# A change to a kernel

A Trainium2 kernel in raw Bass. Each change is traced through the code before it is run; then its result is given, and at the end why.

## The inputs

From the reference program:

~~~python
kernel_name = 'mk_flamingo_gated_d2_seqx_r8_c0c386'
~~~

The reference program's inputs, by name, type and shape:

~~~text
x: float32 [4, 256, 256]
ctx_512: float32 [4, 256, 64]
g_xattn: float32 [2]
g_ffn: float32 [2]
L0_xattn_W_k: float32 [64, 64]
L0_xattn_b_k: float32 [64]
L0_xattn_ln_gamma: float32 [256]
L0_xattn_ln_beta: float32 [256]
L0_ffn_weight: float32 [256, 256]
L0_ffn_scale: float32 [256]
L0_ffn_expert_masks: float32 [32, 256, 256]
L0_ffn_router_w: float32 [32, 256]
L1_xattn_Wq: float32 [64, 64]
L1_xattn_Wk: float32 [64, 64]
L1_xattn_gamma_raw: float32 []
L1_ffn_gate_w: float32 [64, 256]
L1_ffn_gu_w: float32 [64, 128, 256]
L1_ffn_dp_w: float32 [64, 256, 64]
L1_ffn_sh_gate_w: float32 [64, 256]
L1_ffn_sh_up_w: float32 [64, 256]
L1_ffn_sh_down_w: float32 [256, 64]
L1_ffn_sh_gate1_w: float32 [1, 256]
~~~

## The kernel

This version passes the check below. Parts that the changes do not touch are left out, as marked.

~~~python
from contextlib import ExitStack
import concourse.bass as bass
from concourse import mybir
ALU = mybir.AluOpType
ACT = mybir.ActivationFunctionType
F32 = mybir.dt.float32
F16 = mybir.dt.float16
U32 = mybir.dt.uint32
I32 = mybir.dt.int32
AX_X = mybir.AxisListType.X
P = 128
B, S, D = 4, 256, 256
DC = 64
T = B * S // P
HT = T // 2
HN = HT * P
C = D // P
# ... lines 18 to 24 left out
PAIRS = E1 // 2
# ... lines 26 to 35 left out
        self.engine, self.sem, self.n = engine, sem, 0
# ... lines 37 to 40 left out
    def need(self, step):
        self.engine.wait_ge(self.sem, step)
def flamingo_block(nc, x, ctx_t, g_xattn, g_ffn, wk_t, b_k, ln_gamma, ln_beta, w0_t, scale0, masks_t,
                   router_t, wq1_t, wk1_t, gamma_raw, gate_t, gu_t, dp_t, shg_t, shu_t, shd_t, shgate_t, out):
    with ExitStack() as stack:
        def sb(name, shape, dt=F32):
            return stack.enter_context(nc.sbuf_tensor(name, shape, dt))
        def sem(name):
            return stack.enter_context(nc.semaphore(name))
        X = sb("X", [P, T, D])
        XN = sb("XN", [P, T, D])
        Z = sb("Z", [P, T, D])
        SIM = sb("SIM", [P, T, S])
# ... lines 54 to 61 left out
        kvc_t = arena[0:DC, 4096:6144].bitcast(F32)
# ... lines 63 to 77 left out
        kv_t = early[0:DC, 1024:2048]
# ... lines 79 to 83 left out
        x16 = late[:, 0:4096].rearrange("p (h s c n) -> p h s c n", h=2, s=2, c=C)
        w_rows = early[:, 2048:4096].rearrange("p (s n) -> p s n", s=WS)
        w_t = early[0:E1 + 1, 4096:5120].rearrange("p (h n) -> p h n", h=2)
        xn_t = sb("xn_t", [P, 2, C, 2 * P])
# ... lines 88 to 90 left out
        ident = sb("ident", [P, P])
# ... lines 92 to 105 left out
        k_sum = sb("k_sum", [DC, B])
# ... lines 107 to 115 left out
        tg = sb("tg", [P, 5])
        k_mix = sb("k_mix", [P, 4])
# ... lines 118 to 147 left out
        bank = [stack.enter_context(nc.psum_tensor(f"bank{j}", [P, 512], F32)) for j in range(8)]
        ps_kv = [bank[3], bank[4]]
# ... lines 150 to 162 left out
        ps_sym = [bank[1], bank[2]], [bank[1], bank[2]]
# ... lines 164 to 166 left out
        ps_x3t = [bank[0], bank[7]], [bank[2], bank[1]]
        ps_xr = [bank[1], bank[3], bank[1], bank[7]]
        ps_down = [bank[0], bank[7]]
        ps_first = [bank[1], bank[2]]
# ... lines 171 to 180 left out
        gates_done = sem("gates_done")
        var_ready, rstd_ready = sem("var_ready"), sem("rstd_ready")
        mask_ready = sem("mask_ready")
        proj_ready, proj_copied = sem("proj_ready"), sem("proj_copied")
        kvc_ready, gram_ready, gram_copied = sem("kvc_ready"), sem("gram_ready"), sem("gram_copied")
# ... lines 186 to 205 left out
        th_ready, adj_ready, sym_ready = sem("th_ready"), sem("adj_ready"), sem("sym_ready")
        hi_ready, lo_ready = sem("hi_ready"), sem("lo_ready")
        xn3_ready, x3t_ready, x3t_copied = sem("xn3_ready"), sem("x3t_ready"), sem("x3t_copied")
        x16hi_ready, x16_ready = sem("x16hi_ready"), sem("x16_ready")
        logits1_ready, top_ready, exp1_ready = sem("logits1_ready"), sem("top_ready"), sem("exp1_ready")
# ... lines 211 to 214 left out
        silu_ready, gated_ready, inter_ready = sem("silu_ready"), sem("gated_ready"), sem("inter_ready")
        ihi_ready, ilo_ready, ilo1_ready = sem("ihi_ready"), sem("ilo_ready"), sem("ilo1_ready")
        down_ready, first_ready = sem("down_ready"), sem("first_ready")
# ... lines 218 to 224 stand in the diff
        gu_d = gu_t.rearrange("(c p) q n -> p c q n", p=P)
        dp_d = dp_t.rearrange("(q p) n -> p q n", p=P)
        stage_gu = [stage[:, s, 0:512].rearrange("p (c n) -> p c n", c=C) for s in range(2)]
# ... lines 228 to 235 left out
        def _(sp):
            def load_row(dst, src, signal):
                sp.dma_start(dst, src.rearrange("(a d) -> a d", a=1).to_broadcast([P, src.shape[0]])
# ... lines 239 to 252 left out
            sp.dma_start(wk_sb[0:DC, :], wk_t).then_inc(attn_in, 16)
            sp.dma_start(wk_sb[DC:DC + 1, :], b_k.rearrange("(a d) -> a d", a=1)).then_inc(attn_in, 16)
# ... lines 255 to 269 left out
            sp.dma_start(rows_v, zero[:, None, :].to_broadcast([P, ROWS, 2 * D])).then_inc(zero_out, 16)
# ... lines 271 to 285 left out
            def load_weights(h, n, s):
                if isinstance(n, int) and n % NS == 0:
                    for e in range(2):
                        sp.dma_start(w_rows[e * I1 // 2:(e + 1) * I1 // 2, s, :],
                                     w_d[h, E1:E1 + 1, :].to_broadcast([I1 // 2, HN])).then_inc(w_in[s], 16)
# ... lines 291 to 321 left out
        def _(pool):
            steps = Steps(pool, pool_step)
            nc.gpsimd.memset(ctx_sb[DC:DC + 1, :], 1.0).then_inc(ones_set, 1)
# ... lines 325 to 351 left out
            def rsqrt(r, n):
                pool.wait_ge(var_ready, r + 1)
                nc.gpsimd.tensor_tensor(rstd[:, r, 0:n], var_in[:, r, 0:n], minus_half[:, 0:n],
                                        ALU.pow).then_inc(rstd_ready, 1)
            def low_half(q):
                s = q % 2
                pool.wait_ge(hi_ready, q + 1)
                nc.gpsimd.tensor_tensor(gu16[:, q, 1, :, :], stage_gu[s], gu16[:, q, 0, :, :], ALU.subtract)
                nc.gpsimd.tensor_tensor(dp16[:, q, 1, :], stage_dn[s], dp16[:, q, 0, :],
                                        ALU.subtract).then_inc(lo_ready, 1)
# ... lines 362 to 374 left out
            def gather(h):
                pool.wait_ge(y_out, 16 * PIECES * (h + 1))
                for k in range(HT):
                    nc.gpsimd.indirect_dma_start(
                        out=Z[:, HT * h + k, :], out_offset=None, in_=y_d[h],
                        in_offset=bass.IndirectOffsetOnAxis(ap=slot[:, h, k:k + 1], axis=0)
                    ).then_inc(y_in[HT * h + k], 16)
            rsqrt(0, HT)
            pool.wait_ge(shared_hi, 2)
            nc.gpsimd.tensor_tensor(shared16[:, 1, :, :], shared_stage, shared16[:, 0, :, :],
# ... lines 385 to 390 stand in the diff
                                        ALU.subtract).then_inc(rows_ready, 1)
            def add_rows(t):
                pool.wait_ge(zw_ready, t + 1)
                m = steps(nc.gpsimd.tensor_tensor(Z[:, t, :], Z[:, t, :], scale_sb[:, :], ALU.mult))
                steps.need(m)
                nc.gpsimd.tensor_tensor(X[:, t, :], X[:, t, :], Z[:, t, :], ALU.add).then_inc(rows_added, 1)
            def low_step(n, s, m=P):
                pool.wait_ge(inter_ready, n + 1)
                pool.wait_ge(ihi_ready, n + 1)
                nc.gpsimd.tensor_tensor(inter16[0:m, s, 1, :], inter[0:m, s, :], inter16[0:m, s, 0, :], ALU.subtract
                                        ).then_inc(ilo_ready, 1)
            rsqrt(1, HT)
            low_half(0)
            rsqrt(2, HT)
            low_half(1)
# ... lines 406 to 414 stand in the diff
            gather(0)
            pool.wait_ge(late_in, 16 * 4)
# ... lines 417 to 428 stand in the diff
                low_step(n, (n + 1) % 2)
                if n == 10:
# ... lines 431 to 437 stand in the diff
        @block.scalar
        def _(act):
            def copy(dst, src, scale=1.0):
                return nc.scalar.activation(dst, src, ACT.Copy, scale=scale)
            act.dma_start(ctx_sb[0:DC, :], ctx_t).then_inc(ctx_in, 16)
            act.dma_start(wqk_sb[:, 0:DC], wq1_t).then_inc(qk_in, 16)
# ... lines 444 to 450 stand in the diff
                    act.wait_ge(sim_ready, b - 1)
                copy(x_t[:, b % 2, :, :].rearrange("p c n -> p (c n)"), ps_tr[b % 2][:, :]).then_inc(xt0_copied, 1)
            def gram_rows(b):
                act.wait_ge(gram_ready, b + 1)
                copy(gram[:, b, :, :].rearrange("p c n -> p (c n)"), ps_gram[b % 2][:, :]).then_inc(gram_copied, 1)
            def scale_rows(h):
                act.wait_ge(rstd_ready, 2 * h + 1)
                for t in range(HT * h, HT * h + HT):
                    act.wait_ge(sim_used, t + 1)
                    copy(Z[:, t, :], Z[:, t, :], rstd[:, 2 * h, t % HT:t % HT + 1]).then_inc(zr_ready, 1)
            def norm_rows(h, *tiles):
                act.wait_ge(nmr_ready, h + 1)
                act.wait_ge(sim_ready, 2 * h + 2)
                for t in tiles:
                    for dst in (rows16[:, t, 0, :], XN[:, t, :]):
                        last = nc.scalar.activation(dst, X[:, t, :], ACT.Identity, bias=nmr[:, t:t + 1],
                                                    scale=rstd[:, 2 * h + 1, t % HT:t % HT + 1])
                    last.then_inc(hi16_ready, 1)
            def mix_rows(h):
                act.wait_ge(mix_ready, h + 1)
                for t in range(HT * h, HT * h + HT):
                    k = t % HT
                    nc.scalar.activation(Z[:, t, :], X[:, t, :], ACT.Identity, bias=mix[:, 2, k:k + 1],
                                         scale=mix[:, 1, k:k + 1]).then_inc(mixed, 1)
            def softmax_rows(h):
                for t in range(HT * h, HT * h + HT):
                    act.wait_ge(z_ready, h + 1)
                    nc.scalar.activation(Z[:, t, :], Z[:, t, :], ACT.Exp, bias=nmax[:, t:t + 1],
                                         accum_out=den[:, t:t + 1]).then_inc(exp_ready, 1)
            def qk_rows(h):
                for j, dst in enumerate((q_t, k_t)):
                    act.wait_ge(proj_ready, 3 + h)
                    copy(dst, ps_kv[h][j * DC:(j + 1) * DC, :]).then_inc(proj_copied, 1)
            def sim1_rows(h, *ks):
                for k in ks:
                    act.wait_ge(sim1_ready, 2 * h + k + 1)
                    t = 4 * h + 2 * k
                    copy(SIM[:, t:t + 2, :].rearrange("p t n -> p (t n)"), ps_sim1[k][:, :],
                         SIM1_SCALE).then_inc(sim1_copied, 1)
            def high_half(q):
                s = q % 2
                act.wait_ge(stage_in[s], 32 * (q // 2 + 1))
                if q == 4:
                    act.wait_ge(y_ready, PIECES)
                if q == 9:
                    act.wait_ge(y_ready, 2 * PIECES)
                copy(gu16[:, q, 0, :, :], stage_gu[s])
                copy(dp16[:, q, 0, :], stage_dn[s]).then_inc(hi_ready, 1)
# ... lines 499 to 508 left out
            nc.scalar.activation(tg[:, 0:4], gates[:, 0:4], ACT.Tanh).then_inc(act_step, 1)
            nc.scalar.activation(tg[:, 4:5], gates[:, 4:5], ACT.Tanh, scale=0.5).then_inc(gates_done, 1)
            act.wait_ge(small_in, 16 * 3)
            copy(shared16[:, 0, :, :], shared_stage).then_inc(shared_hi, 1)
            copy(shared_dn16[:, 0, :], shared_dn_stage).then_inc(shared_hi, 1)
# ... lines 514 to 518 left out
            def router_rows(h):
                for u in (2 * h, 2 * h + 1):
# ... lines 521 to 523 left out
                    copy(xn_t[:, u % 2, :, :].rearrange("p c n -> p (c n)"), ps_xr[u][:, :]).then_inc(xnt_copied, 1)
            def router_exp(h):
                act.wait_ge(max_ready, h + 1)
                for t in range(HT * h, HT * h + HT):
                    last = nc.scalar.activation(lg[:, t % HT, 0:E0], lg0[:, t % HT, :], ACT.Exp,
                                                bias=nm0[:, t:t + 1], scale=rstd[:, 2 * h + 1, t % HT:t % HT + 1],
                                                accum_out=den1[:, t:t + 1])
# ... lines 531 to 540 left out
            def expert_rows(h, p):
# ... lines 542 to 544 left out
                copy(ys[:, 2 * p:2 * p + 2, :].rearrange("p k d -> p (k d)"), ps_y[p % 2][:, :]).then_inc(y_copied, 1)
# ... lines 546 to 548 left out
            def tanh_rows(h):
                act.wait_ge(rows_ready, HT * (h + 1))
                rows = XN[:, HT * h:HT * h + HT, :].rearrange("p t n -> p (t n)")
# ... lines 552 to 554 left out
                nc.scalar.activation(rows, rows, ACT.Copy, bias=1.0).then_inc(th_ready, 1)
# ... lines 556 to 564 left out
            high_half(3)
# ... lines 566 to 589 left out
            def weigh_rows(*tiles):
                for t in tiles:
                    act.wait_ge(y_in[t], 16)
                    copy(Z[:, t, :], Z[:, t, :], wtop[:, t:t + 1]).then_inc(zw_ready, 1)
            load_rows(1)
            high_half(4)
            high_half(5)
# ... lines 597 to 608 left out
            store_rows(1, 2)
            expert_rows(1, 3)
            routed_rows(1, 5)
# ... lines 612 to 628 stand in the diff
            def top_rows(h):
                for t in range(4 * h, 4 * h + 4):
                    act.wait_ge(top_ready, h + 1)
# ... lines 632 to 634 left out
            def prep_weights(h):
                act.wait_ge(wt_ready, h + 1)
                copy(w_t[:, h, :], ps_prep[0:E1 + 1, :]).then_inc(wt_copied, 1)
            def silu_step(n, s, m=P):
# ... lines 639 to 641 left out
                if m == I1:
                    copy(up_sh[:, :], ps_gate[s][I1:P, :]).then_inc(up_copied, 1)
                nc.scalar.activation(silu[0:m, s, :], ps_gate[s][0:m, :], ACT.Silu).then_inc(silu_ready, 1)
            def high_step(n, s, m=P):
# ... lines 646 to 648 left out
                copy(inter16[0:m, s, 0, :], inter[0:m, s, :]).then_inc(ihi_ready, 1)
# ... lines 650 to 656 left out
            for n in range(2, NS):
                s = (n + 1) % 2
                silu_step(n, s)
# ... lines 660 to 666 stand in the diff
                if n == 5:
                    weigh_rows(HT + 2, HT + 3)
                if n == 6:
                    tanh_rows(1)
                if n == 14:
                    mix_rows(1)
# ... lines 673 to 680 left out
            with act.Fori(0, (PAIRS - 2) // 2) as turn:
# ... lines 682 to 687 left out
        def _(pe):
            mm = nc.tensor.matmul
            def keep_busy(n, dst):
                for _ in range(n):
                    mm(dst.rearrange("p (a b) -> p a b", a=4), ones16[:, :],
                       ones16[:, None, :].to_broadcast([P, 4, P]), start=True, stop=True)
            pe.wait_ge(ones16_set, 1)
            keep_busy(10, bank[7][:, :])
# ... lines 696 to 698 left out
            for h in range(2):
                mm(ps_kv[h][0:DC, :], wk_sb[:, :], ctx_sb[:, h * 512:(h + 1) * 512], start=True, stop=True
                   ).then_inc(proj_ready, 1)
            pe.wait_ge(const_set, 9)
            def transpose_x(b):
# ... lines 704 to 706 left out
                for c in range(C):
                    for k in range(2):
                        last = nc.tensor.transpose(ps_tr[b % 2][:, c * 256 + k * P:c * 256 + (k + 1) * P],
                                                   X[:, 2 * b + k, c * P:(c + 1) * P], ident[:, :])
                last.then_inc(xt0_ready, 1)
            def gram_of(b):
                pe.wait_ge(kvc_ready, b // 2 + 1)
# ... lines 714 to 727 left out
            def router_mean():
                pe.wait_ge(router_in, 16)
                pe.wait_ge(proj_copied, 2)
# ... lines 731 to 733 left out
            def qk(h):
                pe.wait_ge(qk_in, 32)
                pe.wait_ge(proj_copied, 2)
# ... lines 737 to 740 left out
            def sim1(h, *ks):
                pe.wait_ge(proj_copied, 4 + 2 * h)
# ... lines 743 to 767 left out
            def router_x(us):
                for u in us:
# ... lines 770 to 772 left out
                    elif u == 1:
                        pe.wait_ge(proj_copied, 4)
# ... lines 775 to 795 left out
            def ranks(h):
# ... lines 797 to 800 left out
                mm(ps_rank, before16[:, :], oh16[:, :, :].rearrange("p t e -> p (t e)"), start=True, stop=False,
                   skip_group_check=True)
                for i in range(HT - 1):
                    mm(ps_rank[:, (i + 1) * E0:].rearrange("p (t e) -> p t e", e=E0), ones16[:, :],
                       oh16[:, i, None, :].to_broadcast([P, HT - 1 - i, E0]), start=False, stop=(i == HT - 2),
                       skip_group_check=True)
                for i in range(HT):
                    last = mm(ps_count, oh16[:, i, :], ones16[:, 0:1], start=(i == 0), stop=(i == HT - 1))
                last.then_inc(rank_ready, 1)
            def owners(h):
                pe.wait_ge(spare_ready, h + 1)
                mm(ps_prior, n_spare16[:, :], before16[0:E0, 0:E0], start=True, stop=True)
                mm(ps_prior_e, before16[0:E0, 0:E0], n_spare16[:, 0:1], start=True, stop=True).then_inc(prior_ready, 1)
            def owners_of(h):
                pe.wait_ge(started_ready, h + 1)
                mm(ps_owner, ones16[0:E0, 0:E0], started16[:, :], start=True, stop=True).then_inc(owner_ready, 1)
# ... lines 817 to 832 left out
            def experts(h, p, *ks):
                n = PIECES * h + p
                pe.wait_ge(mask_ready, min(2 * p + 2, MB))
                if n < 2:
                    pe.wait_ge(proj_copied, 6)
# ... lines 838 to 844 left out
                for k in ks or (0, 1):
                    for i in range(2 * C):
                        c, s = i // 2, i % 2
                        for j in range(4):
                            e = 4 * (2 * p + k) + j
                            w = m16[:, e, c, :] if e < E0 else wov[h][min(e - E0, SPARE - 1)][:, c, :]
                            last = mm(ps_y[p % 2][CAP * j:CAP * (j + 1), k * D:(k + 1) * D],
                                      xT[:, h, 2 * p + k, c, s, CAP * j:CAP * (j + 1)], w,
# ... lines 853 to 876 stand in the diff
                    for c in range(C):
                        for k in range(2):
                            last = nc.tensor.transpose(ps_x3t[h][u % 2][:, c * 256 + k * P:c * 256 + (k + 1) * P],
                                                       XN[:, 2 * u + k, c * P:(c + 1) * P], ident[:, :])
                    last.then_inc(x3t_ready, 1)
            def prep_logits(h):
                pe.wait_ge(x3t_copied, 2 * h + 2)
                pe.wait_ge(late_in, 16 * 4)
                for k in range(HT):
                    for c in range(C):
                        last = mm(ps_prep[:, k * 80:k * 80 + E1 + 1], xn_t[:, k // 2, c, (k % 2) * P:(k % 2 + 1) * P],
                                  gate_sb[:, c, :], start=(c == 0), stop=(c == C - 1))
                last.then_inc(logits1_ready, 1)
            def prep_wt(h):
                pe.wait_ge(w1_ready, HT * h + HT)
                for k in range(HT):
                    last = nc.tensor.transpose(ps_prep[0:E1 + 1, k * P:(k + 1) * P], w1[:, k, :], ident[:, :])
                last.then_inc(wt_ready, 1)
            SPLIT = ((0, 0), (0, 1), (1, 0))
            def project_shared(s, h):
                k = 0
                for a, b in SPLIT:
                    for c in range(C):
                        last = mm(ps_gate[s][:, :], shared16[:, a, c, :], x16[:, h, b, c, :],
# ... lines 901 to 905 left out
            def project(n, s, q, h):
                for part, (dst, ready) in enumerate(((ps_gate[s], gate_ready), (ps_up[s], up_ready))):
                    k = 0
                    for a, b in SPLIT:
                        for c in range(C):
                            w = gu16[:, bass.ds(q, 1), a, c, part * P:(part + 1) * P].rearrange("p q n -> p (q n)")
                            last = mm(dst[:, :], w, x16[:, h, b, c, :], start=(k == 0), stop=(k == 3 * C - 1))
                            k += 1
                    last.then_inc(ready, 1)
            def first_weights(n, m=P):
                if n == 0:
                    pe.wait_ge(wt_copied, 1)
                    one = ident[0:E1 + 1, E1:E1 + 1].to_broadcast([E1 + 1, I1])
# ... lines 919 to 921 left out
                mm(ps_first[n][0:m, :], one, w_t[:, 0, :], start=True, stop=True).then_inc(first_ready, 1)
            def down(n, s, q, m=P):
# ... lines 924 to 927 left out
                for k in range(HT):
                    dst = ps_down[k // 2][:, (k % 2) * D:(k % 2 + 1) * D]
# ... lines 930 to 936 left out
                    if isinstance(n, int) and n == 2 * NS - 1 and k == HT // 2 - 1:
                        last.then_inc(bank_done, 1)
# ... lines 939 to 942 left out
            def shared_step(h):
                pe.wait_ge(x16_ready, 2 * h + 2)
                if h == 0:
                    pe.wait_ge(shared_set, 2)
                    pe.wait_ge(x3t_copied, 2)
# ... lines 948 to 959 left out
            keep_busy(8, bank[0][:, :])
# ... lines 961 to 963 left out
            keep_busy(4, bank[0][:, :])
            ranks(0)
            keep_busy(2, bank[0][:, :])
            owners(0)
            keep_busy(2, bank[0][:, :])
            owners_of(0)
            keep_busy(36, bank[0][:, :])
# ... lines 971 to 983 left out
            routed_x(0, 5)
            owners(1)
            experts(0, 4, 0)
# ... lines 987 to 999 stand in the diff
            experts(1, 3)
# ... lines 1001 to 1009 stand in the diff
            shared_step(0)
            pair_step(0, 0, 0)
# ... lines 1012 to 1016 left out
            for n in range(3, NS):
# ... lines 1018 to 1026 left out
                if n == 21:
                    symmetric(1, 0)
                if n == 22:
                    symmetric(1, 1)
# ... lines 1031 to 1037 left out
            with pe.Fori(0, (PAIRS - 2) // 2) as turn:
# ... lines 1039 to 1044 left out
        def _(dve):
# ... lines 1046 to 1048 left out
            ROUNDS = -(-TOPK // 8)
            found = {}
            def rounds():
                last = None
                for t in range(T):
                    src = SIM[:, t, :]
# ... lines 1055 to 1067 left out
            used = [0]
            def find(n):
                for _ in range(n):
                    next(finder, None)
                    used[0] += 1
            def adjacency(t):
# ... lines 1074 to 1076 left out
                v.scalar_tensor_tensor(SIM[:, t, :], SIM[:, t, :], t8[:, t, k:k + 1], XN[:, t, :], ALU.is_ge, ALU.mult
                                       ).then_inc(adj_ready, 1)
            def moments(src, t):
                return v.bn_stats(bn[:, t, :], src)
            def norm_request(tiles, sources, mul, eps, wait=lambda t: None):
# ... lines 1082 to 1091 left out
                v.tensor_scalar(var_in[:, r, 0:len(tiles)], mv[:, tiles[0]:tiles[-1] + 1, 1], mul, eps,
                                ALU.mult, ALU.add).then_inc(var_ready, 1)
# ... lines 1094 to 1096 left out
            def x_moments(h):
# ... lines 1098 to 1105 left out
                steps.need(m)
                k = EPS_SIM / (SIM_SCALE * SIM_SCALE)
                steps(v.tensor_scalar(soft_eps[:, tiles[0]:tiles[-1] + 1], mv[:, tiles[0]:tiles[-1] + 1, 1], k, k * EPS,
# ... lines 1109 to 1122 stand in the diff
                    v.tensor_scalar(XN[:, t, :], X[:, t, :], mv[:, t, 0:1], rstd[:, r, k:k + 1],
                                    ALU.subtract, ALU.mult).then_inc(ready, 1)
            def sim_bank(t):
                return ps_sim[t // 2][:, (t % 2) * 256:(t % 2 + 1) * 256]
            def similarity(h):
# ... lines 1128 to 1139 left out
                v.tensor_tensor(var_in[:, r, 0:HT], mv[:, a:z, 1], soft_eps[:, a:z], ALU.add).then_inc(var_ready, 1)
                for t in tiles:
                    if t == HT:
                        dve.wait_ge(shared_set, 2)
                    v.scalar_tensor_tensor(Z[:, t, :], sim_bank(t), mv[:, t, 0:1], gamma_sb[:, :],
                                           ALU.subtract, ALU.mult).then_inc(sim_used, 1)
            def similarity_rows(h):
                tiles = tiles_of(h)
                a, z = tiles[0], tiles[-1] + 1
                for t in tiles:
                    dve.wait_ge(zr_ready, t + 1)
                    m = steps(v.tensor_tensor_reduce(Z[:, t, :], Z[:, t, :], beta_sb[:, :], 1.0, NEG, ALU.add, ALU.max,
                                                     rden[:, t:t + 1]))
                steps.need(m)
                v.tensor_scalar(nmax[:, a:z], rden[:, a:z], -1.0, None, ALU.mult).then_inc(z_ready, 1)
            def attend(h):
# ... lines 1156 to 1160 left out
                m = steps(v.tensor_scalar(rden[:, a:z], rden[:, a:z], tg[:, 0:1], None, ALU.mult))
                steps.need(m)
                for t in tiles:
                    v.scalar_tensor_tensor(X[:, t, :], Z[:, t, :], rden[:, t:t + 1], X[:, t, :],
                                           ALU.mult, ALU.add).then_inc(x1_ready, 1)
# ... lines 1166 to 1173 left out
            def choose(h):
# ... lines 1175 to 1189 left out
                v.tensor_tensor(oh16[:, :, :], iota[:, None, :].to_broadcast([P, HT, E0]),
                                idxf[:, :, None].to_broadcast([P, HT, E0]), ALU.is_equal).then_inc(oh_ready, 1)
# ... lines 1192 to 1207 left out
            def assign_slots(h):
# ... lines 1209 to 1219 left out
                v.scalar_tensor_tensor(slot[:, h, :], place[:, :], float(CAP), rank_off[:, 0, :],
                                       ALU.mult, ALU.add).then_inc(slot_ready, 1)
            def set_owners(h):
                dve.wait_ge(owner_ready, h + 1)
                v.tensor_scalar(spare_e[0:1, h, :], ps_owner[0:1, :], -1.0, None, ALU.add).then_inc(owner_set, 1)
# ... lines 1225 to 1242 left out
            def rows_ask(h):
# ... lines 1244 to 1246 left out
                v.tensor_scalar(var_in[:, rows_mark[1], :], mv[:, HT * h:HT * h + HT, 1], 1.0, EPS, ALU.mult, ALU.add
                                ).then_inc(var_ready, 1)
            def rows_affine(h):
# ... lines 1250 to 1252 left out
                m = steps(v.tensor_scalar(mix[:, 0, :], rstd[:, r, :], k_mix[:, 0:1], None, ALU.mult))
                steps.need(m)
                steps(v.scalar_tensor_tensor(mix[:, 2, :], mv[:, a:z, 0], -1.0, mix[:, 0, :], ALU.mult, ALU.mult))
                v.tensor_scalar(mix[:, 1, :], mix[:, 0, :], 1.0, None, ALU.add).then_inc(mix_ready, 1)
            def rows_mix(h, *tiles):
                for t in tiles or tiles_of(h):
                    dve.wait_ge(mixed, t + 1)
                    dve.wait_ge(sym_ready, t // 2 + 1)
                    row = ps_sym[h][t % HT // 2][:, (t % 2) * D:(t % 2 + 1) * D]
                    rows_mark[0] = steps(v.scalar_tensor_tensor(X[:, t, :], row, k_mix[:, 1:2], Z[:, t, :],
                                                                ALU.mult, ALU.add))
            def rows_mixed(h):
# ... lines 1265 to 1277 left out
                for t in tiles:
                    steps.need(done[t])
                    m = steps(v.bn_aggr(mv[:, t, :], bn[:, t, :]))
# ... lines 1281 to 1290 stand in the diff
                    v.tensor_tensor(x16[:, h, 1, :, a:z], xn_t[:, u % 2, :, :], x16[:, h, 0, :, a:z],
                                    ALU.subtract).then_inc(x16_ready, 1)
            top_mark = {}
            def top_find(h):
                dve.wait_ge(logits1_ready, h + 1)
# ... lines 1296 to 1301 left out
                v.tensor_scalar(nmax[:, HT * h:HT * h + HT], top[:, :, 0], -1.0, None, ALU.mult).then_inc(top_ready, 1)
                for k in range(HT):
                    top_mark[k] = steps(v.match_replace(rep[:, k, :], top[:, k, :], lg[:, k, 0:E1], NEG))
            def top_weigh(h):
                tiles = tiles_of(h)
                a, z = tiles[0], tiles[-1] + 1
                for k, t in enumerate(tiles):
                    steps.need(top_mark[k])
                    dve.wait_ge(exp1_ready, t + 1)
                    m = steps(v.scalar_tensor_tensor(ex1[:, k, :], rep[:, k, :], NEG, ex1[:, k, :],
                                                     ALU.is_equal, ALU.mult, accum_out=den[:, t:t + 1]))
                steps(v.tensor_scalar(w1[:, :, E1], sgt[:, a:z], 0.5, 0.5, ALU.mult, ALU.add))
# ... lines 1314 to 1316 left out
                for k, t in enumerate(tiles):
                    v.tensor_scalar(w1[:, k, 0:E1], ex1[:, k, :], rden[:, t:t + 1], None, ALU.mult
                                    ).then_inc(w1_ready, 1)
            def mask_weights(m):
                dve.wait_ge(mask_in[m], 16 * C)
                w = m16[:, ME * m:ME * (m + 1), :, :]
                for c in range(C):
                    last = v.tensor_tensor(w[:, :, c, :], w[:, :, c, :], tern16[:, c, None, :].to_broadcast([P, ME, D]),
                                           ALU.mult)
# ... lines 1326 to 1335 left out
            v.tensor_tensor(tern16[:, :, :], tern16[:, :, :], w0_sb, ALU.subtract).then_inc(tern_set, 1)
            dve.wait_ge(tern_set, 1)
            dve.wait_ge(const_set, 9)
            v.tensor_copy(pick[:, :, :], ident[0:E1 + 1, 0:2, None].to_broadcast([E1 + 1, 2, I1])).then_inc(pick_set, 1)
            find(6)
            dve.wait_ge(norm_in, 16 * 2)
            similarity(0)
            mask_weights(0)
            similarity_rows(0)
            dve.wait_ge(mean_ready, 1)
# ... lines 1346 to 1356 stand in the diff
            similarity(1)
            attended(0)
            dve.wait_ge(const_set, 9)
            choose(0)
            find(5)
            assign_spares(0)
            find(1)
# ... lines 1364 to 1371 left out
            find(2)
            attended(1)
            find(7)
            choose(1)
            find(2)
            assign_spares(1)
            find(2)
            assign_owners(1)
            assign_slots(1)
            find(2)
            set_owners(1)
            weights_of_rows(1)
            need_of = 2 * ROUNDS - 1
            seen = 0
            def thresholds(n):
                nonlocal seen
                for _ in range(n):
                    find(1)
                    if used[0] == (seen + 1) * need_of:
                        adjacency(seen)
                        seen += 1
# ... lines 1393 to 1399 stand in the diff
            thresholds(2)
            rows_stats(2)
# ... lines 1402 to 1416 stand in the diff
                dve.wait_ge(up_ready, n + 1)
                dve.wait_ge(silu_ready, n + 1)
                if m == I1:
                    dve.wait_ge(up_copied, n // NS + 1)
                up = up_sh[:, :] if m == I1 else ps_up[s][:, :]
                v.tensor_tensor(gated[0:m, s, :], silu[0:m, s, :], up, ALU.mult).then_inc(gated_ready, 1)
            def weigh_step(n, s, m=P, first=False, slot=None, loads=None):
                if slot is None:
# ... lines 1425 to 1436 left out
                v.tensor_tensor(inter[0:m, s, :], gated[0:m, s, :], row, ALU.mult).then_inc(inter_ready, 1)
# ... lines 1438 to 1440 left out
            def low_step(n, s, m=P):
                dve.wait_ge(inter_ready, n + 1)
                dve.wait_ge(ihi_ready, n + 1)
                v.tensor_tensor(inter16[0:m, s, 1, :], inter[0:m, s, :], inter16[0:m, s, 0, :], ALU.subtract
                                ).then_inc(ilo1_ready, 1)
            def final(h):
                dve.wait_ge(bank_done, 1) if h else dve.wait_ge(down_ready, NS)
                for k in range(HT):
                    t = HT * h + k
                    if h and k == HT // 2:
                        dve.wait_ge(down_ready, 2 * NS)
                    v.scalar_tensor_tensor(X[:, t, :], ps_down[k // 2][:, (k % 2) * D:(k % 2 + 1) * D], tg[:, 3:4],
                                           X[:, t, :], ALU.mult, ALU.add).then_inc(out_ready, 1)
            gate_step(0, 1, I1)
            gate_step(1, 0)
            weigh_step(0, 1, I1, first=True)
            weigh_step(1, 0, first=True)
# ... lines 1458 to 1464 stand in the diff
                    rows_ask(1)
                if n == 13:
                    rows_affine(1)
# ... lines 1468 to 1479 left out
                    top_weigh(1)
                while n >= 6 and seen < T and used[0] >= (seen + 1) * need_of:
                    adjacency(seen)
# ... lines 1483 to 1490 stand in the diff
                    n0 = NS + 2 + j
                    gate_up(turn * WS + n0, j % 2, slot=n0 % WS, loads=turn + (n0 // WS + 1))
                    low_step(turn * WS + n0, j % 2)
# ... lines 1494 to 1496 left out
            final(1)
def kernel(**inputs):
# ... lines 1499 to 1502 left out
    laid = {
        "x": a["x"],
        "ctx_t": a["ctx_512"].reshape(B * S, DC).T,
# ... lines 1506 to 1514 left out
        "gu_t": a["L1_ffn_gu_w"].reshape(PAIRS, 2, 2, I1, D).transpose(4, 0, 2, 1, 3).reshape(D, PAIRS, 4 * I1),
# ... lines 1516 to 1525 left out
    out = nc.dram_tensor("out", (B, S, D), F32, kind="ExternalOutput").ap()
# ... lines 1527 to 1529 left out
~~~

## The check

Each version is built for the chip and then run in the instruction-level simulator with its race detector on. The run must end, and the outputs must be finite and agree with the reference within bounds. A version can fail by a data race, a semaphore race, a deadlock, NaN or inf, wrong values, a read of memory that it has not written, or a refusal by the build. The simulator fills memory that was never written with NaN and refuses most reads of bytes that still belong to an earlier tile.

## Change 1, to the kernel above

~~~diff
--- before.py
+++ after.py
@@ -218,7 +218,7 @@
         pick_set, up_copied, ones16_set = sem("pick_set"), sem("up_copied"), sem("ones16_set")
         out_ready, out_done = sem("out_ready"), sem("out_done")
         logits1_copied = sem("logits1_copied")
-        bank_done = sem("bank_done")
+        bank_done, factors_set = sem("bank_done"), sem("factors_set")
         x_d = x.rearrange("b s d -> (b s) d").rearrange("(t p) d -> p t d", p=P)
         out_d = out.rearrange("b s d -> (b s) d").rearrange("(t p) d -> p t d", p=P)
         mask_d = masks_t.rearrange("(c p) (m e o) -> p m c e o", p=P, m=MB, e=ME)
@@ -385,6 +385,13 @@
                                     ALU.subtract).then_inc(shared_set, 1)
             nc.gpsimd.tensor_tensor(shared_dn16[:, 1, :], shared_dn_stage, shared_dn16[:, 0, :],
                                     ALU.subtract).then_inc(shared_set, 1)
+            pool.wait_ge(gates_done, 1)
+            steps(nc.gpsimd.tensor_scalar(k_mix[:, 2:3], tg[:, 4:5], -0.5, 0.5, ALU.mult, ALU.add))
+            m = steps(nc.gpsimd.tensor_scalar(k_mix[:, 3:4], tg[:, 4:5], 0.125, 0.125, ALU.mult, ALU.add))
+            steps.need(m)
+            for k in range(2):
+                last = nc.gpsimd.tensor_tensor(k_mix[:, k:k + 1], k_mix[:, 2 + k:3 + k], tg[:, 1:2], ALU.mult)
+            last.then_inc(factors_set, 1)
             def low_rows(t):
                 pool.wait_ge(hi16_ready, t + 1)
                 nc.gpsimd.tensor_tensor(rows16[:, t, 1, :], XN[:, t, :], rows16[:, t, 0, :],
@@ -406,9 +413,9 @@
             for t in range(HT):
                 low_rows(t)
             scatter(0)
+            rsqrt(3, HT)
             low_half(2)
             low_half(3)
-            rsqrt(3, HT)
             for t in range(HT, T):
                 low_rows(t)
             scatter(1)
@@ -417,12 +424,10 @@
             for t in range(HT):
                 add_rows(t)
             rsqrt(4, HT)
+            rsqrt(5, HT)
+            gather(1)
             low_half(4)
             low_half(5)
-            rsqrt(5, HT)
-            low_half(6)
-            gather(1)
-            low_half(7)
             low_step(0, 1, I1)
             low_step(1, 0)
             for n in range(2, NS):
@@ -431,7 +436,7 @@
                     rsqrt(6, HT)
                 if 4 <= n < 4 + HT:
                     add_rows(n)
-                if 4 <= n < PAIRS - 4:
+                if n < PAIRS - 4:
                     low_half(n + 4)
                 if n == 24:
                     rsqrt(7, HT)
@@ -444,7 +449,10 @@
             act.dma_start(wqk_sb[:, DC:], wk1_t).then_inc(qk_in, 16)
             for h in range(2):
                 act.wait_ge(proj_ready, h + 1)
-                copy(kv_t[:, h * 512:(h + 1) * 512], ps_kv[h][0:DC, :]).then_inc(proj_copied, 1)
+                for b in (2 * h, 2 * h + 1):
+                    last = nc.scalar.activation(kv_t[:, b * S:(b + 1) * S], ps_kv[h][0:DC, (b % 2) * S:(b % 2 + 1) * S],
+                                                ACT.Identity, accum_out=k_sum[:, b:b + 1])
+                last.then_inc(proj_copied, 1)
             def x_rows(b):
                 act.wait_ge(xt0_ready, b + 1)
                 if b >= 2:
@@ -612,17 +620,22 @@
             store_rows(1, 3)
             expert_rows(1, 4)
             store_rows(1, 4)
+            mix_rows(0)
             expert_rows(1, 5)
             store_rows(1, 5)
-            mix_rows(0)
-            high_half(6)
-            high_half(7)
             def prep_rows(h):
+                if h == 0:
+                    act.wait_ge(x3t_ready, 1)
+                    copy(xn_t[:, 0, :, :].rearrange("p c n -> p (c n)"), ps_x3t[0][0][:, :]).then_inc(x3t_copied, 1)
+                    for u in range(2):
+                        act.wait_ge(x3t_ready, u + 1)
+                        copy(x16[:, 0, 0, :, u * 256:(u + 1) * 256],
+                             ps_x3t[0][u][:, :].rearrange("p (c n) -> p c n", c=C)).then_inc(x16hi_ready, 1)
+                    return
                 for u in (2 * h, 2 * h + 1):
                     act.wait_ge(x3t_ready, u + 1)
-                    if u >= 2:
-                        act.wait_ge(x16_ready, u - 1)
-                        act.wait_ge(logits1_ready, h)
+                    act.wait_ge(x16_ready, u - 1)
+                    act.wait_ge(logits1_ready, h)
                     copy(xn_t[:, u % 2, :, :].rearrange("p c n -> p (c n)"), ps_x3t[h][u % 2][:, :]).then_inc(x3t_copied, 1)
                     act.wait_ge(x3t_copied, u + 1)
                     copy(x16[:, h, 0, :, (u % 2) * 256:(u % 2 + 1) * 256], xn_t[:, u % 2, :, :]).then_inc(x16hi_ready, 1)
@@ -660,7 +673,7 @@
                 if n == NS - 1:
                     prep_weights(1)
                 high_step(n, s)
-                if 4 <= n < PAIRS - 4:
+                if n < PAIRS - 4:
                     high_half(n + 4)
                 if n == 3:
                     weigh_rows(HT, HT + 1)
@@ -853,24 +866,23 @@
                                       start=(i == 0), stop=(i == 2 * C - 1), skip_group_check=True)
                 if k == 1:
                     last.then_inc(y_ready, 1)
-            def symmetric(h, which=None):
-                for k in (0, 1) if which is None else (which,):
-                    pe.wait_ge(adj_ready, 4 * h + 2 * k + 2)
-                    dst = ps_sym[h][k]
-                    if h == 0:
+            def symmetric(h, k, *parts):
+                dst = ps_sym[h][k]
+                for j in parts or (0, 1):
+                    pe.wait_ge(adj_ready, 4 * h + 2 * k + j + 1)
+                    if h == 0 and j == 0:
                         pe.wait_ge(xnt_copied, 4)
                         pe.wait_ge(rank_read, 2)
                         pe.wait_ge(owner_set, 2)
                     if h == 1:
                         pe.wait_ge(wt_copied, 1)
+                    rows = SIM[:, 4 * h + 2 * k + j, :]
+                    mm(dst[:, j * S:(j + 1) * S], ident[:, :], rows, start=(j == 0), stop=True, skip_group_check=True)
                     for i in range(2):
-                        mm(dst[:, i * 256:(i + 1) * 256], ident[:, :], SIM[:, 4 * h + 2 * k + i, :],
-                           start=True, stop=False, skip_group_check=True)
-                        for j in range(2):
-                            last = mm(dst[:, i * 256 + j * P:i * 256 + (j + 1) * P],
-                                      SIM[:, 4 * h + 2 * k + j, i * P:(i + 1) * P], ident[:, :],
-                                      start=False, stop=True, skip_group_check=True)
-                    last.then_inc(sym_ready, 1)
+                        last = mm(dst[:, i * S + j * P:i * S + (j + 1) * P], rows[:, i * P:(i + 1) * P], ident[:, :],
+                                  start=False, stop=True, skip_group_check=True)
+                    if j == 1:
+                        last.then_inc(sym_ready, 1)
             def prep_x3t(h):
                 for u in (2 * h, 2 * h + 1):
                     pe.wait_ge(xn3_ready, 2 * u + 2)
@@ -987,13 +999,13 @@
             owners_of(1)
             experts(0, 4, 1)
             experts(0, 5)
-            keep_busy(8, bank[0][:, :])
             routed_x(1, 0)
             routed_x(1, 1)
             symmetric(0, 0)
             experts(1, 0)
             routed_x(1, 2)
             experts(1, 1)
+            symmetric(0, 1, 0)
             routed_x(1, 3)
             experts(1, 2)
             routed_x(1, 4)
@@ -1001,9 +1013,9 @@
             routed_x(1, 5)
             experts(1, 4)
             experts(1, 5)
-            keep_busy(6, bank[0][:, :])
-            symmetric(0, 1)
-            keep_busy(24, bank[0][:, :])
+            keep_busy(4, bank[0][:, :])
+            symmetric(0, 1, 1)
+            keep_busy(16, bank[0][:, :])
             prep_x3t(0)
             keep_busy(3, bank[5][:, :])
             prep_logits(0)
@@ -1109,14 +1121,12 @@
                                       ALU.mult, ALU.add))
             def center_kv(h):
                 dve.wait_ge(proj_copied, h + 1)
-                kv3 = kv_t[:, h * 512:(h + 1) * 512].rearrange("p (b n) -> p b n", b=2)
-                m = steps(v.tensor_reduce(k_sum[:, 2 * h:2 * h + 2], kv3, AX_X, ALU.add))
-                steps.need(m)
                 m = steps(v.tensor_scalar(k_sum[:, 2 * h:2 * h + 2], k_sum[:, 2 * h:2 * h + 2], 1.0 / S, None, ALU.mult))
                 steps.need(m)
-                v.tensor_tensor(kvc_t[:, h * 512:(h + 1) * 512].rearrange("p (b n) -> p b n", b=2), kv3,
-                                k_sum[:, 2 * h:2 * h + 2, None].to_broadcast([DC, 2, S]), ALU.subtract
-                                ).then_inc(kvc_ready, 1)
+                for b in (2 * h, 2 * h + 1):
+                    last = v.tensor_scalar(kvc_t[:, b * S:(b + 1) * S], kv_t[:, b * S:(b + 1) * S], k_sum[:, b:b + 1],
+                                           None, ALU.subtract)
+                last.then_inc(kvc_ready, 1)
             def normalise(r, h, ready):
                 dve.wait_ge(rstd_ready, r + 1)
                 for k, t in enumerate(tiles_of(h)):
@@ -1281,10 +1291,15 @@
                 steps.need(m)
                 v.tensor_scalar(var_in[:, r, :], mv[:, HT * h:HT * h + HT, 1], 1.0, EPS, ALU.mult, ALU.add
                                 ).then_inc(var_ready, 1)
+            def copy_turned():
+                dve.wait_ge(x3t_ready, 2)
+                v.tensor_copy(xn_t[:, 1, :, :].rearrange("p c n -> p (c n)"), ps_x3t[0][1][:, :]).then_inc(x3t_copied, 1)
             def rows_normalise(h):
                 dve.wait_ge(adj_ready, HT * (h + 1))
                 normalise(rows_mark[1], h, xn3_ready)
             def lows(h):
+                if h == 0:
+                    dve.wait_ge(x3t_copied, 2)
                 for u in (2 * h, 2 * h + 1):
                     dve.wait_ge(x16hi_ready, u + 1)
                     a, z = (u % 2) * 256, (u % 2 + 1) * 256
@@ -1346,11 +1361,6 @@
             v.tensor_tensor(router_c[:, :, :], router_sb[:, :, :], ps_mean[:, None, 0:E0].to_broadcast([P, C, E0]),
                             ALU.subtract).then_inc(router_set, 1)
             dve.wait_ge(gates_done, 1)
-            steps(v.tensor_scalar(k_mix[:, 2:3], tg[:, 4:5], -0.5, 0.5, ALU.mult, ALU.add))
-            m = steps(v.tensor_scalar(k_mix[:, 3:4], tg[:, 4:5], 0.125, 0.125, ALU.mult, ALU.add))
-            steps.need(m)
-            steps(v.tensor_tensor(k_mix[:, 0:1], k_mix[:, 2:3], tg[:, 1:2], ALU.mult))
-            steps(v.tensor_tensor(k_mix[:, 1:2], k_mix[:, 3:4], tg[:, 1:2], ALU.mult))
             mask_weights(1)
             find(2)
             attend(0)
@@ -1393,7 +1403,7 @@
             while used[0] >= (seen + 1) * need_of:
                 adjacency(seen)
                 seen += 1
-            thresholds(HT * need_of - used[0] - 8)
+            thresholds(HT * need_of - used[0] - 12)
             rows_stats(0)
             thresholds(2)
             rows_stats(1)
@@ -1402,15 +1412,18 @@
             thresholds(2)
             rows_stats(3)
             rows_ask(0)
-            thresholds(2)
-            find(2)
+            thresholds(3)
+            dve.wait_ge(factors_set, 1)
             rows_affine(0)
+            thresholds(3)
             rows_mixed(0)
             find(3)
             rows_normalise(0)
-            find(5)
+            find(3)
+            copy_turned()
+            find(1)
             lows(0)
-            find(3)
+            find(2)
             top_find(0)
             top_weigh(0)
             def gate_step(n, s, m=P):
@@ -1458,7 +1471,7 @@
             for n in range(2, NS):
                 s = (n + 1) % 2
                 gate_up(n, s)
-                find(4 if n in (2, 3, 4) or n > 8 else 3)
+                find(4 if n in (2, 3, 4) else 3 if n < 14 else 5)
                 if 7 <= n < 7 + HT:
                     rows_stats(n - 3)
                 if n == 10:
@@ -1483,8 +1496,8 @@
                     seen += 1
             gate_up(NS, 0, I1)
             low_step(NS, 0, I1)
+            final(0)
             gate_up(NS + 1, 1)
-            final(0)
             low_step(NS + 1, 1)
             with dve.Fori(0, (NS - WS + 1) // WS) as turn:
                 for j in range(WS):
~~~

### Trace

1. The hunks, in order.
 - A new semaphore, `factors_set`.
 - Pool computes `k_mix` from `tg`, replacing five DVE lines.
 - `rsqrt(3, HT)` moves ahead of `low_half(2)`. `rsqrt(5, HT)` and `gather(1)` move ahead of `low_half(4)`. `low_half(6)` and `low_half(7)` move into the loop.
 - ACT copies `ps_kv` one batch at a time, with `accum_out=k_sum`.
 - `mix_rows(0)` goes before `expert_rows(1, 5)`. `high_half(6)` and `high_half(7)` enter the loop. `prep_rows(0)` reads `ps_x3t` (banks 0 and 7) directly into `x16`.
 - `symmetric` is split by source tile (banks 1 and 2), and `keep_busy` counts change.
 - `center_kv` loses its reduction.
 - `copy_turned` is new on DVE (bank 7, `xn_t[:, 1]`, `x3t_copied`), and `lows(0)` gains a wait.
 - `find`/`thresholds` counts change, and `final(0)` goes after `gate_up(NS + 1, 1)`.

2. `k_mix` on Pool. The wait `gates_done` 1 follows both Tanh writes of `tg` on ACT. Columns 2 and 3 are counted by `steps`, and `steps.need(m)` covers both counts before columns 0 and 1 are formed. DVE waits `factors_set` 1 before `rows_affine(0)`, and `rows_mix` comes later on that queue. The increment is on k=1 only; GpSimd keeps instructions in FIFO per core, and column 0 is read on the same partitions, so k=0 is done when all cores report k=1. All operands are SBUF. Pool cannot stall here: `shared_hi` 2, already awaited, is raised by ACT after `gates_done`.

3. k/v sums. For h=0, b=0 and 1 read bank columns 0:256 and 256:512 into `kv_t` 0:512, with sums in `k_sum[:, 0]` and `[:, 1]`. One increment per h keeps the `proj_copied` values at 1 and 2. DVE waits h+1, scales in place, waits its own step, then subtracts a [64,1] scalar. Scaled sums give the same means, and every byte is written before its read.

4. Pool order: can `rsqrt(5)` ahead of `low_half(4)` close a cycle? `rsqrt(5)` needs `rows_mixed(0)`, hence `sym_ready` 2 and `mixed`. `mixed` needs `rows_affine(0)`, hence `rsqrt(4)`, earlier on Pool. `sym_ready` 2 needs experts(1,5) on PE and `adj_ready` 4. ACT needs `low_half(2)` and `low_half(3)` for the staging of q=4 and 5, and both precede. q=6 staging presumably wants `low_half(4)`, and ACT asks for it only at n=2, after its stores for `gather(1)`. The SP load lines are left out; no printed line makes a cycle.

5. `mix_rows(0)` before `expert_rows(1, 5)`: could PE then block DVE? ACT waits `mix_ready`; DVE reaches `rows_affine(0)` without the PE result of `experts(1, 5)`. The `thresholds` budget is 2+2+2+3+3 = 12, matching `- 12`, so `adjacency(3)` falls in the last group and `adj_ready` 4 precedes `rows_mixed(0)`. PE wants `adj_ready` 3 after `experts(1, 1)`, and DVE gives it without any PE result of the second expert half. No cycle.

6. `symmetric` arithmetic, one bank.
 - j=0: the start clears the bank's bits and writes columns 0:256. i=0 adds to 0:128. i=1 lands on 256:384 with bits clear, so it overwrites and sets them.
 - j=1 without start: 256:384 adds, 384:512 overwrites, then 128:256 and 384:512 add.
 This is the old sum in another order, by the `has_written` rule of the Trainium skill's PSUM page. Between parts for (0,1) PE writes bank 0 by `keep_busy`; the banks of `routed_x` and `ps_y` are left out. The earlier write of bank 2 keeps `rank_read` 2 and `owner_set` 2. For h=1 the first write now waits `adj_ready` 5 rather than 6; at n=21 the `ps_first` readers are long past, and `wt_copied` is kept.

7. `prep_rows(0)`: may PE overwrite banks 0 and 7 while ACT still reads them for `x16`, since `x3t_copied` is raised earlier? The next users are `ps_down`, after `shared_step(0)`, which waits `x16_ready` 2. `lows(0)` raises that after `x16hi_ready` 2, raised by those very ACT reads. `lows` also waits `x3t_copied` 2, so both halves of `xn_t` are present. Earlier PE reads of `xn_t` precede `x3t_ready` in PE order.

8. `x3t_copied` now has two incrementers. Every wait for 2 needs both, because the third increment waits `x16_ready` 1, which itself follows a wait for 2. The ACT wait for 3 is then unambiguous.

9. Bank 7: ACT's `x16` copy for u=1 and DVE's `copy_turned` both wait only `x3t_ready` 2 and both read `ps_x3t[0][1]`. Does anything keep them apart? No printed line does. ACT first makes two bank 0 copies, so overlap depends on timing. The PSUM page says that on silicon even two reads by different engines collide in one bank and quadrant. For a race detector no byte is written by either side, so this is not an ordinary data race; whether the simulator checks read against read is not shown. It stays open as the main risk.

10. DVE counts. From HT*need_of, the new finds are 3+3+1+2 = 9 before the loop, against 13. By n=20 the totals are 9+12+27+35 = 83, against 13+12+12+48 = 85. By n=21 they are 88 and 89. `symmetric(1, 1)` at n=22 needs 4*need_of finds. TOPK is left out; only a value within a couple of the old margin would suffer.

11. `final(0)` after `gate_up(NS + 1, 1)`: PE must project step NS+1 before `down` of NS waits on `out_ready`. Those PE lines are left out, but the double-buffered `ps_gate[s]` fits a projection one step ahead of `down`. No printed line contradicts it.

12. Weighing. Values, counts and write orders close. The riskiest new access is the pair of bank 7 reads in step 9, with no closing line for hardware collision, though both are ordered after the PE write by `x3t_ready` 2 and before the next write by `x16_ready` 2. The forecast is a pass, with a bank conflict as the likeliest failure and a stall around `final(0)` next.

Verdict before the run: it passes the check (chance of passing: 66 in 100).

### Result

The version failed with a data race.

~~~text
PsumBankConflict: PSUM bank conflict (core 0): DVE READ(bank7) and the earlier Activation READ(bank7) both use PSUM bank 7, partitions 0-31, and nothing orders them: the earlier instruction is Activation instruction #138 and engine DVE is only synchronized with Activation instructions through #133.
Prior Instruction I-1563 : ACT Activation wait:S[x3t_ready]>=2 out=[dt.float16@early_set+256:[[10240, 128], [512, 2], [1, 256]]] in=[dt.float32@bank7_set:[[512, 128], [1, 512]], 0, 1, 0] func=ActivationFunctionType.Copy  update:S[x16hi_ready]++1
Current Instruction I-4575 : DVE TensorCopy wait:S[x3t_ready]>=2 out=[dt.float32@xn_t_set+512:[[1024, 128], [1, 512]]] in=[dt.float32@bank7_set:[[512, 128], [1, 512]]]  update:S[x3t_copied]++1
~~~

## Trying a fix

Step 9 found this: Activation #138 (I-1563) is the `x16` copy for u=1, I-4575 is `copy_turned`. DVE knows Activation only through #133. A repair can order these reads; `x16hi_ready` 2, raised by I-1563 itself, does so, and `lows(0)` awaits it anyway.

~~~diff
--- before.py
+++ after.py
@@ -1294,4 +1294,5 @@
             def copy_turned():
                 dve.wait_ge(x3t_ready, 2)
+                dve.wait_ge(x16hi_ready, 2)
                 v.tensor_copy(xn_t[:, 1, :, :].rearrange("p c n -> p (c n)"), ps_x3t[0][1][:, :]).then_inc(x3t_copied, 1)
             def rows_normalise(h):
~~~

The second increment of `x16hi_ready` completes with the ACT read of bank 7, so the DVE read follows it. ACT needs nothing from `copy_turned` before that increment, and the third one waits for `x16_ready` 1, which comes after `lows(0)` starts; no cycle or miscount arises. The remaining risk is a later fault that this one hid, in the moved `final(0)`, which now stands before `gate_up(NS + 1, 1)`, or in the `find` counts. Chance of passing: 83 in 100.

The patched version passed the check.

The run confirms that the added wait ends the bank 7 conflict and that the moved `final(0)` does not stall there; the patched version was not run on a chip. The patch cures the fault. Another place is `prep_rows(0)`: ACT could wait for `x3t_copied` 2 and fill the second half of `x16` from `xn_t[:, 1]`. No hunk was tested alone.

## Why change 1 failed

The deciding rule is in the Trainium skill's PSUM page, and the simulator enforces it: two engines may not use one bank and quadrant at once, reads against reads included. Before the change ACT alone read these transposes: it copied the bank to `xn_t` and filled `x16` from there.

Results of the failing version on a chip could be wrong: the page reports `PSUM_COLLISION` and mostly wrong data for ScalarE and VectorE reads that overlap. Whether these two overlap on a chip was not tested.

The trace in hindsight. Step 9 found the exact pair and saw that both sides wait only `x3t_ready` 2, then discounted it: "For a race detector no byte is written by either side, so this is not an ordinary data race". It left open whether two reads are checked against each other. The PSUM page counts read against read as a collision, as the step itself noted. With no ordering line printed, the page was reason enough to forecast a failure; "overlap depends on timing" did not close it.

Step 11 reads its hunk backwards: "`final(0)` after `gate_up(NS + 1, 1)`". Step 1 says the same. The diff puts `final(0)` before that call, so the suspected stall was argued for the wrong order. The patched version keeps those lines and ran to the end. The find counts of step 10 recount correctly.

Step 12 ranked the bank 7 pair as the riskiest access and still forecast a pass.

To carry over. When a change gives a second engine a read of a PSUM bank that another engine already reads, look for a wait, or a chain of waits, that orders the two readers. A shared wait on the PE writer orders neither against the other. Accesses of one bank and quadrant by two engines conflict when nothing orders them, whether they read or write.
